# A change to a kernel

A Trainium2 kernel in raw Bass. Each change is traced through the code before it is run; then its result is given, and at the end why.

## The inputs

From the reference program:

~~~python
kernel_name = 'mk_macaron_d1_jaxref_r8_abf78f'
_drawn_inputs = setup_inputs
def setup_inputs(seed: int=0):
    np.random.seed(seed)
    _w = jnp.asarray
    def _L0_attn_setup():
        import jax, jax.numpy as jnp
        import numpy as np
        D_MODEL = 128
        N_HEADS = 16
        HEAD_DIM = D_MODEL // N_HEADS
        SCALE = HEAD_DIM ** (-0.5)
        MIN_VAL = jnp.finfo(jnp.float32).min
        def _split_heads(y):
            B, T, _ = y.shape
            return y.reshape(B, T, N_HEADS, HEAD_DIM).transpose(0, 2, 1, 3)
        key = jax.random.key(seed)
        ks = jax.random.split(key, 7)
        B, T = (1, 256)
        s = D_MODEL ** (-0.5)
        return {'x': jax.random.normal(ks[0], (B, T, D_MODEL), dtype=jnp.float32), 'Wq': jax.random.normal(ks[1], (D_MODEL, D_MODEL), dtype=jnp.float32) * s, 'Wk1': jax.random.normal(ks[2], (D_MODEL, D_MODEL), dtype=jnp.float32) * s, 'Wk2': jax.random.normal(ks[3], (D_MODEL, D_MODEL), dtype=jnp.float32) * s, 'Wv': jax.random.normal(ks[4], (D_MODEL, D_MODEL), dtype=jnp.float32) * s, 'Wo': jax.random.normal(ks[5], (D_MODEL, D_MODEL), dtype=jnp.float32) * s, 'lambda_logit': jnp.zeros((N_HEADS,), dtype=jnp.float32)}
    _L0_attn_in = _L0_attn_setup()
    def _L0_ffn_setup():
        import jax, jax.numpy as jnp
        import numpy as np
        B, S, H, F, E = (4, 256, 128, 512, 8)
        key = jax.random.key(seed)
        ks = jax.random.split(key, 8)
        s = 1.0 / np.sqrt(H)
        sf = 1.0 / np.sqrt(F)
        return {'x': jax.random.normal(ks[0], (B, S, H), jnp.float32), 'wr': jax.random.uniform(ks[1], (H, E), jnp.float32, -s, s), 'br': jax.random.uniform(ks[2], (E,), jnp.float32, -s, s), 'w1': jax.random.uniform(ks[3], (E, H, F), jnp.float32, -s, s), 'b1': jax.random.uniform(ks[4], (E, F), jnp.float32, -s, s), 'w2': jax.random.uniform(ks[5], (E, F, H), jnp.float32, -sf, sf), 'b2': jax.random.uniform(ks[6], (E, H), jnp.float32, -sf, sf)}
    _L0_ffn_in = _L0_ffn_setup()
    _d = {'L0_attn_x': _L0_attn_in['x'], 'L0_attn_Wq': _L0_attn_in['Wq'], 'L0_attn_Wk1': _L0_attn_in['Wk1'], 'L0_attn_Wk2': _L0_attn_in['Wk2'], 'L0_attn_Wv': _L0_attn_in['Wv'], 'L0_attn_Wo': _L0_attn_in['Wo'], 'L0_attn_lambda_logit': _L0_attn_in['lambda_logit'], 'L0_ffn_wr': _L0_ffn_in['wr'], 'L0_ffn_br': _L0_ffn_in['br'], 'L0_ffn_w1': _L0_ffn_in['w1'], 'L0_ffn_b1': _L0_ffn_in['b1'], 'L0_ffn_w2': _L0_ffn_in['w2'], 'L0_ffn_b2': _L0_ffn_in['b2']}
    _x0 = _d['L0_attn_x']
    _d['L0_attn_x'] = jax.random.normal(jax.random.fold_in(jax.random.key(seed), 1), (4, 512, 128), dtype=_x0.dtype)
    del _x0
    return _d
def setup_inputs(seed=0):
    import zlib
    import numpy as np
    out = dict(_drawn_inputs(seed))
    spreads = {'L0_attn_lambda_logit': (0.0, 0.612)}
    factors = {'L0_ffn_b1': 2.761}
    for name, (base, spread) in spreads.items():
        noise = np.random.default_rng([zlib.crc32(name.encode()), seed]).standard_normal(out[name].shape)
        drawn = base * np.exp(spread * noise) if base else spread * noise
        out[name] = jnp.asarray(drawn.astype(out[name].dtype))
    for name, factor in factors.items():
        out[name] = (out[name] * factor).astype(out[name].dtype)
    return out
~~~

## The kernel

This version passes the check below. Parts that the changes do not touch are left out, as marked.

~~~python
from contextlib import ExitStack
import concourse.bass as bass
from concourse import mybir
ALU = mybir.AluOpType
ACT = mybir.ActivationFunctionType
AX = mybir.AxisListType
F32 = mybir.dt.float32
BF16 = mybir.dt.bfloat16
I32 = mybir.dt.int32
U32 = mybir.dt.uint32
P = 128
BATCH, SEQ, D = 4, 512, 128
NBLK = BATCH * SEQ // P
BPB = SEQ // P
HEADS, HD = 16, 8
E, F = 8, 512
# ... lines 17 to 20 left out
MASKED = -3.0e38
LAMBDA_MIN = 1e-30
# ... lines 23 to 28 stand in the diff
COPY_OF = [0, 1, 1]
def group_of(t):
    return max(k for k in range(len(GROUPS)) if FIRST[k] <= t)
ROW = D + 1
# ... lines 33 to 35 left out
TERMS = len(Q_PARTS)
ROWS = TERMS * HD
PARTS = 3
QPB = HEADS // 4
NQ = BATCH * QPB
# ... lines 41 to 47 left out
STACKS = 5
# ... lines 49 to 53 left out
T_AT = [40, 41, 42, 44, 45, 46]
U_AT = [t + 2 for t in T_AT]
# ... lines 56 to 62 stand in the diff
OUT_PROJ, ROUTE_NORM, ROUTE_SCORE, ROUTE_RANK = OUT_TURN + 2, OUT_TURN + 9, OUT_TURN + 11, OUT_TURN + 19
STEPS = (BATCH - 1) * STEPS_B + ROUTE_RANK + 8
def build(nc, x, wq, wk1, wk2, wv, wo, lam, wr, br, w1, b1, w2, b2, out):
    with ExitStack() as ctx:
        def sb(name, shape, dt=F32):
            return ctx.enter_context(nc.sbuf_tensor(name, shape, dt))
        def sem(name):
            return ctx.enter_context(nc.semaphore(name))
        pair = ctx.enter_context(nc.psum_tensor("pair", [P, 3, 2, 512], F32))
        sums = ctx.enter_context(nc.psum_tensor("sums", [P, 512], F32))
        single = ctx.enter_context(nc.psum_tensor("single", [P, 512], F32))
        bank = [pair[:, k // 2, k % 2, :] for k in range(6)] + [sums[:], single[:]]
        X = sb("X", [P, NBLK, D])
        WT = sb("WT", [P, 5, D])
        wr_sb = sb("wr_sb", [P, E])
        br_sb = sb("br_sb", [P, E])
        B1T = sb("B1T", [P, E * FC])
# ... lines 80 to 83 left out
        auxb = sb("auxb", [P, SEQ], BF16)
# ... lines 85 to 108 left out
        place = sb("place", [P, BATCH, BPB, E])
# ... lines 110 to 123 left out
        tiler = sb("tiler", [P, FIRST[-1]], I32)
# ... lines 125 to 129 left out
        parts = sb("parts", [P, 2, 3, SEQ], BF16)
        stack = sb("stack", [P, STACKS, 3, 2, SEQ], BF16)
# ... lines 132 to 165 left out
        W2 = carve(E * FC * D)
        B2B = carve(E * D)
        assert carved[0] == (E1_SLOTS + 1) * E_SIZE
        W1 = carve(W1_SLOTS * F).rearrange("p (s f) -> p s f", f=F)
        hidT = carve(2 * F).rearrange("p (s c k) -> p s c k", s=2, c=FC)
        ytile = carve(4 * D).rearrange("p (s d) -> p s d", d=D)
        tin = carve(2 * ROW).rearrange("p (s d) -> p s d", d=ROW)
        tinT = carve(2 * P).rearrange("p (s d) -> p s d", d=P)
        carved[0] = E_SIZE
        YG = carve(NBLK * D).rearrange("p (t d) -> p t d", d=D)
        padding = carve(PADS * ROW).rearrange("p (k d) -> p k d", d=ROW)
        wraw = carve(5 * D).rearrange("p (t d) -> p t d", d=D)
        braw = carve(P)[0:E * FC, :]
# ... lines 179 to 195 stand in the diff
        w2_in = sem("w2_in")
        pool_set = sem("pool_set")
        dve_set = sem("dve_set")
        act_set = sem("act_set")
        pe_set = sem("pe_set")
        b2_in = sem("b2_in")
        pad_out = sem("pad_out")
# ... lines 203 to 209 stand in the diff
            sp.dma_start(B2B, b2.rearrange("(a e) h -> a (e h)", a=1).to_broadcast([P, E * D])).then_inc(b2_in, 16)
        def setup_sp(sp):
            for b in range(BATCH):
                sp.dma_start(X[:, b * BPB:(b + 1) * BPB, :], x[b].rearrange("(t p) d -> p t d", p=P)).then_inc(x_in[b], 16)
                if b == 0:
                    sp.dma_start(wr_sb[:], wr).then_inc(route_in, 16)
                    sp.dma_start(br_sb[:], br.rearrange("(a e) -> a e", a=1).to_broadcast([P, E])).then_inc(route_in, 16)
            for t, src in enumerate((wq, wk1, wk2, wv, wo)):
# ... lines 218 to 231 stand in the diff
            if part == 0:
                step(pool.memset(ident[:], 0.0))
                step(pool.memset(mhalf[:], -0.5))
                pool.wait_ge(pool_set, n[0])
# ... lines 236 to 241 stand in the diff
                    step(pool.iota(t[:], pattern=[[k, m]], base=base, channel_multiplier=0,
                                   allow_small_or_imprecise_dtypes=True))
                step(pool.iota(number[:], pattern=[[P, NBLK]], base=0, channel_multiplier=1,
                               allow_small_or_imprecise_dtypes=True))
                pool.wait_ge(pool_set, n[0])
                step(pool.affine_select(out=trib[:], in_=onesb[:], compare_op=ALU.is_gt, fill=0.0, base=0,
# ... lines 248 to 263 stand in the diff
                                        pattern=[[1, E], [-1, E]], channel_multiplier=0))
                assert n[0] == SET_TABLE
            if part == 3:
                step(pool.memset(maskb[:], 0.0))
                step(pool.memset(auxb[:], 1.0))
                step(pool.memset(VE[:].rearrange("p s j a c -> p (s j a) c"), 0.0))
                step(pool.memset(ones9[:], 0.0))
                pool.wait_ge(pool_set, n[0])
                step(pool.affine_select(out=maskb[:], in_=maskb[:], compare_op=ALU.is_ge, fill=MASKED, base=0,
                                        pattern=[[-1, P]], channel_multiplier=1))
# ... lines 274 to 277 left out
                step(pool.affine_select(out=auxb[:], in_=auxb[:], compare_op=ALU.is_ge, fill=0.0, base=PARTS - 1,
                                        pattern=[[0, SEQ]], channel_multiplier=-1))
                pool.wait_ge(pool_set, n[0])
                step(pool.affine_select(out=auxb[:], in_=auxb[:], compare_op=ALU.is_ge, fill=1.0, base=4 * PARTS - 1,
                                        pattern=[[0, SEQ]], channel_multiplier=-1))
                assert n[0] == NSET_POOL
        def setup_dve(v):
            v.wait_ge(pool_set, SET_IDENT)
            v.tensor_copy(identb[:], ident[:]).then_inc(dve_set, 1)
            v.wait_ge(act_set, 1)
# ... lines 288 to 293 left out
        def setup_act(a):
            a.wait_ge(small_in, 16 * 7)
            a.activation(lamt[:, 1, :], lamt[:, 0, :], ACT.Exp, scale=-1.0).then_inc(act_set, 1)
            a.wait_ge(pe_set, 1)
            for t in range(3):
                a.copy(WT[:, t, :].rearrange("k (g d h) -> k g d h", h=2, d=HD),
                       bank[6][:, t * D:(t + 1) * D].rearrange("k (g h d) -> k g d h", h=2, d=HD))
            a.copy(WT[:, 3, :], bank[6][:, 3 * D:4 * D])
            a.copy(WT[:, 4, :], bank[7][:, 0:D])
            a.copy(B1T[:], bank[7][:, D:D + E * FC]).then_inc(act_set, 1)
        def setup_pe(pe):
            pe.wait_ge(small_in, 16 * 7)
            for t in range(5):
                pe.transpose(bank[6 + t // 4][:, (t % 4) * D:(t % 4 + 1) * D], wraw[:, t, :], ident[:])
            last = pe.transpose(bank[7][:, D:D + E * FC], braw[:], ident[0:E * FC, 0:E * FC])
            last.then_inc(pe_set, 1)
# ... lines 310 to 344 left out
        class Routing:
            def __init__(self, tag, norm, first):
# ... lines 347 to 354 left out
                self.rank = sem(f"{tag}_rank")
                self.sum = sem(f"{tag}_sum")
                self.seen = sem(f"{tag}_seen")
                self.place = sem(f"{tag}_place")
# ... lines 359 to 362 left out
                self.scattered = [sem(f"{tag}_scattered{k}") for k in range(2)]
            def part(self, b):
# ... lines 365 to 374 left out
            def score_dve(self, v, b, s, src):
                v.tensor_tensor(rsc[:, s], src[:, 0:BPB * E].rearrange("p (j e) -> p j e", e=E),
                                br_sb[:].rearrange("p (a e) -> p a e", a=1).to_broadcast([P, BPB, E]), ALU.add).then_inc(self.rsc, 1)
# ... lines 378 to 395 left out
            def rank_pe(self, pe, b, o):
                pe.wait_ge(self.oh, b + 1)
                pe.wait_ge(self.seen, b + 1)
                r = o[:, 0:BPB * E].rearrange("p (j e) -> p j e", e=E)
                pe.matmul(r, onesb[:], seen[:, self.part(b):self.part(b) + 1, :].to_broadcast([P, BPB, E]),
                          start=True, stop=False, skip_group_check=True)
                for j in range(BPB - 1):
                    pe.matmul(r[:, j + 1:, :], onesb[:], OH[:, b * BPB + j:b * BPB + j + 1, :].to_broadcast([P, BPB - 1 - j, E]),
                              start=False, stop=False, skip_group_check=True)
                return pe.matmul(r, trib[:], OH[:, b * BPB:(b + 1) * BPB, :], start=False, stop=True, skip_group_check=True)
            def place_dve(self, v, b, s, src):
                v.tensor_tensor(place[:, s], src[:, 0:BPB * E].rearrange("p (j e) -> p j e", e=E),
                                over_blocks(ereg), ALU.add).then_inc(self.place, 1)
            def seen_dve(self, v, b, s):
                v.wait_ge(self.sum, b + 1)
                v.tensor_tensor(seen[:, self.part(b), :], seen[:, self.part(b), :], seenf[:, s, :], ALU.add).then_inc(self.seen, 1)
            def picked_dve(self, v, b, s):
                v.wait_ge(self.place, b + 1)
                v.tensor_tensor(place[:, s], place[:, s], OH[:, b * BPB:(b + 1) * BPB, :], ALU.mult).then_inc(self.picked, 1)
            def slot_dve(self, v, b, s):
                v.wait_ge(self.picked, b + 1)
                v.tensor_reduce(slot[:, s, :], place[:, s], AX.X, ALU.add).then_inc(self.slot, 1)
# ... lines 418 to 426 stand in the diff
                    pool.indirect_dma_start(out=XS[self.copy_of(b)], out_offset=bass.IndirectOffsetOnAxis(ap=slotu[:, s, j:j + 1], axis=0),
                                            in_=self.norm.xns(b)[:, j, :], in_offset=None).then_inc(self.scattered[self.part(b)], 16)
        def over_e(t):
            return t.rearrange("p (j a) -> p j a", a=1).to_broadcast([P, BPB, E])
        def over_blocks(t):
            return t[:].rearrange("p (a e) -> p a e", a=1).to_broadcast([P, BPB, E])
        count_p = sem("ffn_count")
        table = sem("ffn_table")
        padded = [sem(f"ffn_padded{k}") for k in range(len(GROUPS))]
# ... lines 436 to 445 left out
        gathered = [sem(f"ffn_gathered{b}") for b in range(BATCH)]
        x_d = sem("ffn_x")
        def count_pe(pe, routing, k):
            last = GROUPS[k][-1]
            pe.wait_ge(routing.seen, last + 2)
            pe.matmul(bank[7][:, 256:256 + E], onesb[:], seen[:, routing.part(last), :], start=True, stop=True).then_inc(count_p, 1)
        TABLE_AT = (0, 2, 7, 12)
        TABLE, TABLE_COUNTS = 17, 2
        def table_dve(v, k, part):
            m = TILES[k]
            n = [TABLE * k + TABLE_AT[part]]
            def step(ins):
                ins.then_inc(table, 1)
                n[0] += 1
                v.wait_ge(table, n[0])
            def mid(t, r, c):
                return t.rearrange("p (a e) -> p a e", a=1).to_broadcast([P, r, c])
            def last(t, r, c):
                return t.rearrange("p (j a) -> p j a", a=1).to_broadcast([P, r, c])
            tiles = slice(FIRST[k], FIRST[k] + m)
            if part == 0:
                v.wait_ge(count_p, k + 1)
                step(v.tensor_copy(cnt[:], bank[7][:, 256:256 + E]))
                step(v.tensor_copy(cnti[:, k, :], cnt[:]))
            if part == 1:
                step(v.tensor_scalar(ntile[:], cnt[:], 1.0 / P, (P - 1) / (2.0 * P), ALU.mult, ALU.add))
                step(v.tensor_copy(ntilei[:], ntile[:]))
                step(v.tensor_copy(ntile[:], ntilei[:]))
                step(v.tensor_tensor(cprod[:], tri8[:], mid(ntile[:], E, E), ALU.mult))
                step(v.tensor_reduce(cend[:], cprod[:], AX.X, ALU.add))
            if part == 2:
                step(v.tensor_tensor(cstart[:], cend[:], ntile[:], ALU.subtract))
                step(v.scalar_tensor_tensor(out=shift[:], in0=cstart[:], scalar=-float(P), in1=ereg[:],
                                            op0=ALU.mult, op1=ALU.add))
                step(v.tensor_tensor(tge[:, 0:m, :], last(iot[:, 0:m], m, E), mid(cend[:], m, E), ALU.is_ge))
                step(v.tensor_reduce(texp[:, 0:m], tge[:, 0:m, :], AX.X, ALU.add))
                step(v.tensor_tensor(tone[:, 0:m, :], last(texp[:, 0:m], m, E + 1), mid(e9[:], m, E + 1), ALU.is_equal))
            if part == 3:
                step(v.tensor_tensor(trow[k][:, :, 0:E], last(iot128[:, 0:m], m, E), mid(shift[:], m, E), ALU.add))
                step(v.tensor_tensor(tone[:, 0:m, :], tone[:, 0:m, :], trow[k], ALU.mult))
                step(v.tensor_reduce(trowf[:, 0:m], tone[:, 0:m, :], AX.X, ALU.add))
                step(v.tensor_copy(tiler[:, tiles], trowf[:, 0:m]))
                step(v.tensor_scalar(tilee[:, tiles], texp[:, 0:m], float(E - 1), None, ALU.min))
                assert n[0] == TABLE * (k + 1)
        def pad(eng, k, experts):
            eng.wait_ge(table, TABLE * k + TABLE_COUNTS)
            eng.wait_ge(pad_out, 16)
            for e in experts:
                n = eng.value_load(cnti[0:1, k, e:e + 1], min_val=0, max_val=BATCH * SEQ)
                eng.dma_start(XS[COPY_OF[k]][bass.ds(n + e * REGION, P), :], PAD[e * P:(e + 1) * P, :]).then_inc(padded[k], 16)
        def have_table(eng, t):
            if t in FIRST:
                eng.wait_ge(table, TABLE * (group_of(t) + 1))
        def expert(eng, t):
            return eng.value_load(tilee[0:1, t:t + 1], min_val=0, max_val=E - 1)
        def load_tile(sp, t, routing):
            s, s3, k = t % 2, t % W1_SLOTS, group_of(t)
            have_table(sp, t)
# ... lines 504 to 512 stand in the diff
                sp.wait_ge(home_d, t - 1)
            sp.dma_start(tin[:, s, :], XS[COPY_OF[k]][bass.ds(row, P), :]).then_inc(tin_in[s], 16)
# ... lines 515 to 517 left out
        def turn_in_pe(pe, t):
# ... lines 519 to 522 left out
            pe.transpose(bank[s][:, 0:P], tin[:, s, 0:D], ident[:]).then_inc(tinT_p, 1)
        def up_pe(pe, t):
# ... lines 525 to 529 left out
            for c in range(FC):
                ins = pe.matmul(bank[2 + s][:, c * P:(c + 1) * P], W1[:, s3, c * P:(c + 1) * P], tinT[:, s, :],
# ... lines 532 to 555 left out
        def turned_in_dve(v, t):
            s = t % 2
            v.wait_ge(tinT_p, t + 1)
            if t >= 2:
                v.wait_ge(hid_p, t - 1)
            v.tensor_copy(tinT[:, s, :], bank[s][:, 0:P]).then_inc(tinT_d, 1)
            v.tensor_copy(home[:, t:t + 1], tin[:, s, D:ROW]).then_inc(home_d, 1)
        def result_dve(v, t):
# ... lines 564 to 567 left out
            v.tensor_tensor(ytile[:, t % 4, :], bank[4 + t % 2][:, 0:D], B2B[:, bass.ds(e * D, D)], ALU.add).then_inc(y_d, 1)
# ... lines 569 to 571 left out
            pool.indirect_dma_start(out=YT[COPY_OF[group_of(t)]], out_offset=bass.IndirectOffsetOnAxis(ap=home[:, t:t + 1], axis=0),
                                    in_=ytile[:, t % 4, :], in_offset=None).then_inc(y_out[t % 4], 16)
# ... lines 574 to 588 stand in the diff
            single_p = sem("at_single_filled")
            single_a = sem("at_single_taken")
            loaded = [sem(f"at_loaded{k}") for k in range(STACKS)]
# ... lines 592 to 614 left out
            ob_d = sem("at_ob")
            res_p = sem("at_res")
# ... lines 617 to 622 stand in the diff
                n, r = divmod(g - at, SLOTS)
                return n if r == 0 and 0 <= n < last else None
            def batch_at(g, at, first=0):
                b, r = divmod(g - at, STEPS_B)
                return b if r == 0 and first <= b < BATCH else None
# ... lines 628 to 696 left out
            def taken(eng, *name):
                if name in TAKEN:
                    eng.wait_ge(pair_a, TAKEN[name] + 1)
                else:
                    eng.wait_ge(single_a, SINGLE[name] + 1)
            def done(eng, *name):
                if name in TAKEN:
                    eng.wait_ge(pair_p, TAKEN[name] + 1)
                else:
                    eng.wait_ge(single_p, SINGLE[name] + 1)
# ... lines 707 to 729 left out
            def scores_pe(pe, g):
# ... lines 731 to 736 left out
                if s == 0:
                    pe.wait_ge(loaded[sl], 6 * 16 * (n // STACKS + 1))
# ... lines 739 to 744 left out
            def scores_t_pe(pe, n, s):
# ... lines 746 to 748 left out
                if n == 0 and s == 0:
                    pe.wait_ge(aux_in, 16 * 8)
# ... lines 751 to 809 left out
            def step_pe(pe, g):
# ... lines 811 to 848 left out
                if b is not None:
                    pe.wait_ge(ob_d, QPB * (b + 1))
# ... lines 851 to 862 left out
                if b is not None:
                    routing.norm.pe(pe, b, empty(pe, "rT", b)).then_inc(single_p, 1)
                b = batch_at(g, ROUTE_SCORE)
                if b is not None:
                    taken(pe, "rT", b)
                    routing.score_pe(pe, b, empty(pe, "score", b)).then_inc(single_p, 1)
                b = batch_at(g, ROUTE_RANK)
                if b is not None:
                    routing.rank_pe(pe, b, empty(pe, "rank", b)).then_inc(single_p, 1)
# ... lines 872 to 894 left out
                a.activation(E2C[:, u % T_SLOTS, 0:2 * cols].rearrange("p (b c) -> p b c", b=2), o[:, :, 0:cols],
                             ACT.Exp).then_inc(pair_a, 1)
# ... lines 897 to 913 stand in the diff
                k = 3 * b + t
                a.wait_ge(res_p, k + 1)
                a.copy(parts_of(b, t)[:, 1, :], full_of(b, t)[:]).then_inc(mid_a, 1)
            def v_act(a, b):
                o = filled(a, "v", b)
                if b >= 2:
                    a.wait_ge(ve_p, QPB * (b - 1))
                a.copy(V[:, b % 2], o[:].rearrange("p (j d) -> p j d", d=D)).then_inc(single_a, 1)
            def step_act(a, g):
# ... lines 923 to 982 left out
                if b is not None:
                    o = filled(a, "score", b)
                    if b >= 1:
                        a.wait_ge(routing.rsc, b)
                    a.copy(rs_sb[:], o[:, 0:BPB * E]).then_inc(single_a, 1)
                b = batch_at(g, ROUTE_RANK)
                if b is not None:
                    o = filled(a, "rank", b)
                    if b >= 1:
                        a.wait_ge(routing.place, b)
# ... lines 993 to 1002 left out
            def row(n, r):
# ... lines 1004 to 1007 left out
            def coef_dve(v, n):
                taken(v, "back", n)
                v.reciprocal(rz[:], row(n, 24)).then_inc(coef_s, 1)
                v.wait_ge(coef_s, 2 * n + 1)
                v.tensor_tensor(cr[:], row(n, 8), rz[:], ALU.mult).then_inc(coef_s, 1)
# ... lines 1013 to 1023 left out
            def finish_dve(v, n):
                u = usums_of(n)
                taken(v, "back", u)
                v.tensor_tensor(zz[:], row(n, 8), of_quad(lam1, n), ALU.mult).then_inc(fin_s, 1)
# ... lines 1028 to 1037 left out
            def step_dve(v, g):
# ... lines 1039 to 1065 left out
                if b is not None:
                    if b >= 1:
                        v.wait_ge(routing.scattered[0], 16 * BPB * b)
# ... lines 1069 to 1103 left out
            def rest(eng, b, t):
                taken(eng, "proj", b, t)
                f = full_of(b, t)
                eng.tensor_tensor(f[:], f[:], parts_of(b, t)[:, 0, :], ALU.subtract).then_inc(res_p, 1)
            def low(eng, b, t):
                k = 3 * b + t
                eng.wait_ge(mid_a, k + 1)
                eng.tensor_tensor(parts_of(b, t)[:, 2, :], full_of(b, t)[:], parts_of(b, t)[:, 1, :], ALU.subtract).then_inc(low_p, 1)
# ... lines 1112 to 1118 left out
            def cut_pool(pool, e):
                return pool.affine_select(out=e, in_=e, compare_op=ALU.is_ge, fill=0.0, base=0,
                                          pattern=[[0, 4], [1, P]], channel_multiplier=-1)
# ... lines 1122 to 1127 left out
            def cut_scaled_pool(pool, n, k):
# ... lines 1129 to 1132 left out
                pool.affine_select(out=e, in_=e, compare_op=ALU.is_ge, fill=0.0, base=0, pattern=[[0, m], [1, P]],
                                   channel_multiplier=-1).then_inc(cutc_p, 1)
# ... lines 1135 to 1182 left out
            def step_pool(pool, g):
# ... lines 1184 to 1210 left out
                if b is not None:
                    taken(pool, "out", b)
                    xb = X[:, b * BPB:(b + 1) * BPB, :]
                    pool.tensor_tensor(xb, xb, xo[:].rearrange("p (j d) -> p j d", d=D), ALU.add).then_inc(xadd, 1)
                b = batch_at(g, OUT_PROJ + 3)
                if b is not None:
                    routing.norm.pool(pool, b, 1)
# ... lines 1218 to 1242 stand in the diff
            def max_sp(sp, n):
                taken(sp, "max", n)
                sp.dma_start(MD[n % 2].rearrange("b r (x q) -> (b r x) q", q=P), mT[:, n % 2, :]).then_inc(md_out, 16)
                sp.wait_ge(md_out, 16 * (n + 1))
                for par in range(2):
                    sp.dma_start(stack[64 * par + ROWS:64 * par + ROWS + 2 * PARTS, n % STACKS, 0, :, :].rearrange("r h n -> r (h n)"),
                                 MD[n % 2, par]).then_inc(m_in[n % 2], 16)
            def log_sp(sp, n):
# ... lines 1251 to 1253 left out
                for par in range(2):
                    row = 64 * par + ROWS + 2 * PARTS
                    sp.dma_start(stack[row:row + PARTS, n % STACKS, 0, :, :].rearrange("r h n -> r (h n)"),
                                 LD[n % 2, par]).then_inc(l_in[n % 2], 16)
            def step_sp(sp, g):
                n = quad_at(g, TURN_MAX)
                if n is not None:
                    max_sp(sp, n)
                n = quad_at(g, TURN_LOG)
# ... lines 1263 to 1291 stand in the diff
                    v.wait_ge(x_d, 1)
                    norm.dve_stats(v, 0, 0)
# ... lines 1294 to 1302 left out
            def ahead_pe(pe, t):
                if t == 18:
                    xnT_pe(pe, 0)
                if t in (19, 20, 21):
                    proj_pe(pe, 0, t - 19)
# ... lines 1308 to 1313 stand in the diff
                    middle_act(a, 0, t - 21)
                if t in (19, 20, 21):
# ... lines 1316 to 1329 stand in the diff
                sp.wait_ge(sums_p, NQ - 1)
                load_second(sp)
# ... lines 1332 to 1334 left out
            def dve_part(v):
                routing.start_dve(v)
# ... lines 1337 to 1342 left out
            def pe_part(pe):
                pe.wait_ge(dve_set, 1)
                pe.wait_ge(pool_set, NSET_POOL)
                for g in range(STEPS):
                    step_pe(pe, g)
            return dict(sp=sp_part, pool=pool_part, dve=dve_part, act=act_part, pe=pe_part,
# ... lines 1349 to 1355 stand in the diff
            v.wait_ge(route1.score, b + 1)
            route1.score_dve(v, b, b, bank[2 + b % 2])
# ... lines 1358 to 1363 left out
        def places_dve(v, b):
            v.wait_ge(route1.rank, b + 1)
            route1.place_dve(v, b, b, bank[4 + b % 2])
# ... lines 1367 to 1370 left out
        def first_dve(v):
            route1.start_dve(v)
            v.wait_ge(x_in[0], 16)
            route1.norm.dve_stats(v, 0, 0)
            v.wait_ge(x_in[1], 16)
            route1.norm.dve_stats(v, 1, 1)
            route1.norm.dve_apply(v, 0, 0)
            v.wait_ge(x_in[2], 16)
            route1.norm.dve_stats(v, 2, 2)
            route1.norm.dve_apply(v, 1, 1)
            v.wait_ge(x_in[3], 16)
            route1.norm.dve_stats(v, 3, 3)
            v.wait_ge(route_in, 16 * 2)
# ... lines 1384 to 1392 stand in the diff
            table_dve(v, 0, 1)
            table_dve(v, 0, 2)
# ... lines 1395 to 1403 stand in the diff
                if t + 1 in FFN1:
                    turned_in_dve(v, t + 1)
                if t - 1 in FFN1:
                    result_dve(v, t - 1)
                if 1 <= t <= 4:
                    table_dve(v, 1, t - 1)
                ahead["dve"](v, t)
        def first_pe(pe):
            pe.wait_ge(pool_set, SET_IDENT)
            route1.norm.pe(pe, 0, bank[0]).then_inc(route1.norm.tr, 1)
            pe.wait_ge(route_in, 16 * 2)
            pe.wait_ge(route1.norm.xnT, 1)
            route1.score_pe(pe, 0, bank[2]).then_inc(route1.score, 1)
# ... lines 1417 to 1482 stand in the diff
        def first_sp(sp):
            setup_sp(sp)
# ... lines 1485 to 1492 stand in the diff
                table_dve(v, 2, part)
            v.wait_ge(b2_in, 16 * 2)
            turned_in_dve(v, FFN2[0])
            for t in list(FFN2) + [FFN2[-1] + 1]:
                if t + 1 in FFN2:
                    turned_in_dve(v, t + 1)
                if t - 1 in FFN2:
                    result_dve(v, t - 1)
            for b in range(BATCH):
                residual_dve(v, 2, b)
        def second_pe(pe):
            count_pe(pe, route2, 2)
            pe.wait_ge(w2_in, 16 * 2)
# ... lines 1506 to 1513 left out
        def second_act(a):
            pad(a, 2, range(1, E, 2))
# ... lines 1516 to 1520 left out
        def second_sp(sp):
            pad(sp, 2, range(0, E, 2))
            for t in FFN2:
# ... lines 1524 to 1530 stand in the diff
            sp.wait_ge(out_stored, 16 * BATCH)
        block = ctx.enter_context(nc.Block())
        @block.sync
        def _(sp):
            first_sp(sp)
            attn["sp"](sp)
            second_sp(sp)
        @block.gpsimd
        def _(pool):
            first_pool(pool)
            attn["pool"](pool)
            second_pool(pool)
        @block.vector
        def _(v):
            first_dve(v)
            attn["dve"](v)
# ... lines 1547 to 1574 left out
~~~

## The check

Each version is built for the chip and then run in the instruction-level simulator with its race detector on. The run must end, and the outputs must be finite and agree with the reference within bounds. A version can fail by a data race, a semaphore race, a deadlock, NaN or inf, wrong values, a read of memory that it has not written, or a refusal by the build. The simulator fills memory that was never written with NaN and refuses most reads of bytes that still belong to an earlier tile.

## Change 1, to the kernel above

~~~diff
--- before.py
+++ after.py
@@ -23,6 +23,7 @@
 REGION = BATCH * SEQ + P
 SPARE = E * REGION
 PADS = 2 * E - 1
+SPARE_AT = [SPARE + E * P, SPARE, SPARE]
 GROUPS = [[0], [1, 2, 3], [0, 1, 2, 3]]
 TILES = [BPB * len(batches) + E - 1 for batches in GROUPS]
 FIRST = [sum(TILES[:k]) for k in range(len(GROUPS) + 1)]
@@ -56,7 +57,7 @@
 USUM_AT = [45, 47, 48, 49]
 LOAD_AHEAD = 6
 FINISH = 2 * SLOTS + BACK + 2
-RESIDUAL = 4
+RESIDUAL = 6
 NEXT_NORM, NEXT_PROJ, NEXT_V = 12, (18, 23, 26), 29
 STEPS_B = QPB * SLOTS
 OUT_TURN = FINISH + STEPS_B - SLOTS + 2
@@ -179,17 +180,19 @@
         assert carved[0] <= 2 * E_SIZE
         carved[0] = 0
         xn_1 = carve(BATCH * BPB * ROW).rearrange("p (s j d) -> p s j d", s=BATCH, j=BPB)
+        parts_3 = xn_1.rearrange("p s j d -> p (s j d)")[:, 0:PARTS * SEQ // 2].bitcast(BF16).rearrange("p (k n) -> p k n", k=PARTS)
         xnT_1 = carve(BATCH * SEQ).rearrange("p (s c) -> p s c", s=BATCH)
         tge = carve(max(TILES) * E).rearrange("p (t e) -> p t e", e=E)
         tone = carve(max(TILES) * (E + 1)).rearrange("p (t e) -> p t e", e=E + 1)
         trow = [carve(TILES[k] * (E + 1)).rearrange("p (t e) -> p t e", e=E + 1) for k in range(2)] + [trow_2[:]]
         assert carved[0] <= E_SIZE
-        XS = [nc.dram_tensor(f"rows_by_expert{k}", [SPARE + E * P, ROW], F32, kind="Internal").ap() for k in range(2)]
+        XS = [nc.dram_tensor(f"rows_by_expert{k}", [SPARE + (PADS if k == 0 else E) * P, ROW], F32, kind="Internal").ap()
+              for k in range(2)]
+        PAD = XS[0][SPARE:SPARE + PADS * P, :]
         YT = [nc.dram_tensor(f"rows_by_token{k}", [BATCH * SEQ + PADS * P, D], F32, kind="Internal").ap() for k in range(2)]
         KD = nc.dram_tensor("stacks", [3, BATCH, TERMS, D, SEQ], BF16, kind="Internal").ap()
         MD = nc.dram_tensor("maxima", [2, 2, 2 * PARTS, 2 * SEQ], BF16, kind="Internal").ap()
         LD = nc.dram_tensor("logarithms", [2, 2, PARTS, 2 * SEQ], BF16, kind="Internal").ap()
-        PAD = nc.dram_tensor("pad_rows", [PADS * P, ROW], F32, kind="Internal").ap()
         x_in = [sem(f"x_in{b}") for b in range(BATCH)]
         route_in = sem("route_in")
         small_in = sem("small_in")
@@ -203,7 +206,7 @@
         aux_in = sem("aux_in")
         spare_zero = sem("spare_zero")
         out_stored = sem("out_stored")
-        SET_IDENT, SET_ROUTE, SET_PAD, SET_TABLE, NSET_POOL = 3, 8, 10, 18, 27
+        SET_IDENT, SET_PAD, SET_ROUTE, SET_TABLE, NSET_POOL = 3, 5, 10, 18, 27
         def load_second(sp):
             sp.dma_start(W2.rearrange("p (e c h) -> p e c h", e=E, c=FC),
                          w2.rearrange("e (c p) h -> p e c h", p=P)).then_inc(w2_in, 16)
@@ -218,14 +221,12 @@
                 sp.dma_start(wraw[:, t, :], src).then_inc(small_in, 16)
             sp.dma_start(lamt[:, 0, :], lam.rearrange("(a e) -> a e", a=1).to_broadcast([P, HEADS])).then_inc(small_in, 16)
             sp.dma_start(braw[:], b1.rearrange("e (c p) -> (e c) p", p=P)).then_inc(small_in, 16)
-            sp.wait_ge(pool_set, SET_PAD)
-            sp.dma_start(PAD.rearrange("(k p) d -> p k d", p=P), padding).then_inc(pad_out, 16)
             load_second(sp)
-            sp.wait_ge(pad_out, 16)
-            for k in range(2):
-                sp.dma_start(XS[k][SPARE:SPARE + (PADS - E) * P, :], PAD[E * P:PADS * P, :]).then_inc(spare_zero, 16)
+        def spare_rows(eng):
+            eng.wait_ge(pad_out, 16)
+            eng.dma_start(XS[1][SPARE:SPARE + (PADS - E) * P, :], PAD[E * P:PADS * P, :]).then_inc(spare_zero, 16)
         def setup_pool(pool, part):
-            n = [(0, SET_IDENT, SET_ROUTE, SET_TABLE)[part]]
+            n = [(0, SET_PAD, SET_ROUTE, SET_TABLE)[part]]
             def step(ins):
                 n[0] += 1
                 return ins.then_inc(pool_set, 1)
@@ -236,6 +237,10 @@
                 step(pool.affine_select(out=ident[:], in_=ident[:], compare_op=ALU.not_equal, fill=1.0, base=0,
                                         pattern=[[-1, P]], channel_multiplier=1))
                 assert n[0] == SET_IDENT
+                step(pool.memset(padding[:, :, 0:D], 0.0))
+                step(pool.iota(padding[:, :, D:ROW], pattern=[[P, PADS], [0, 1]], base=BATCH * SEQ, channel_multiplier=1,
+                               allow_small_or_imprecise_dtypes=True))
+                assert n[0] == SET_PAD
             if part == 1:
                 step(pool.memset(onesb[:], 1.0))
                 for t, base, k, m in ((em8, -8, 1, E), (ereg, 0, REGION, E)):
@@ -248,16 +253,12 @@
                                         pattern=[[1, P]], channel_multiplier=-1))
                 assert n[0] == SET_ROUTE
             if part == 2:
-                step(pool.memset(padding[:, :, 0:D], 0.0))
-                step(pool.iota(padding[:, :, D:ROW], pattern=[[P, PADS], [0, 1]], base=BATCH * SEQ, channel_multiplier=1,
-                               allow_small_or_imprecise_dtypes=True))
-                assert n[0] == SET_PAD
                 step(pool.memset(tri8[:], 1.0))
                 for t, base, k, m in ((e9, 0, 1, E + 1), (iot, 0, 1, max(TILES)), (iot128, 0, P, max(TILES))):
                     step(pool.iota(t[:], pattern=[[k, m]], base=base, channel_multiplier=0,
                                    allow_small_or_imprecise_dtypes=True))
                 for k in range(len(GROUPS)):
-                    step(pool.iota(trow[k][:, :, E:E + 1], pattern=[[-P, TILES[k]], [0, 1]], base=SPARE + (TILES[k] - 1) * P,
+                    step(pool.iota(trow[k][:, :, E:E + 1], pattern=[[-P, TILES[k]], [0, 1]], base=SPARE_AT[k] + (TILES[k] - 1) * P,
                                    channel_multiplier=0, allow_small_or_imprecise_dtypes=True))
                 pool.wait_ge(pool_set, n[0])
                 step(pool.affine_select(out=tri8[:], in_=tri8[:], compare_op=ALU.is_ge, fill=0.0, base=0,
@@ -418,9 +419,10 @@
             def slotu_dve(self, v, b, s):
                 v.wait_ge(self.slot, b + 1)
                 v.tensor_copy(slotu[:, s, :], slot[:, s, :]).then_inc(self.slotu, 1)
-            def scatter_pool(self, pool, b, s):
+            def number_pool(self, pool, b):
                 pool.wait_ge(self.norm.xn, b + 1)
                 pool.tensor_copy(self.norm.xns(b)[:, :, D], number[:, b * BPB:(b + 1) * BPB]).then_inc(self.numbered, 1)
+            def scatter_pool(self, pool, b, s):
                 pool.wait_ge(self.numbered, b + 1)
                 pool.wait_ge(self.slotu, b + 1)
                 for j in range(BPB):
@@ -504,9 +506,10 @@
             if t == FIRST[k]:
                 part = routing.part(GROUPS[k][-1])
                 sp.wait_ge(padded[k], 16 * E)
-                sp.wait_ge(spare_zero, 16 * 2)
+                if k >= 1:
+                    sp.wait_ge(spare_zero, 16)
                 sp.wait_ge(routing.scattered[part], 16 * BPB * len(GROUPS[k]))
-            row = sp.value_load(tiler[0:1, t:t + 1], min_val=0, max_val=SPARE + (E - 1) * P)
+            row = sp.value_load(tiler[0:1, t:t + 1], min_val=0, max_val=SPARE_AT[k] + (E - 2) * P)
             e = expert(sp, t)
             if t >= 2:
                 sp.wait_ge(tinT_p, t - 1)
@@ -574,15 +577,15 @@
         def given_back(eng, k):
             for s in range(4):
                 eng.wait_ge(y_out[s], 16 * ((FIRST[k + 1] + 3 - s) // 4))
-        def gather_sp(sp, k, b):
-            sp.dma_start(YG[:, b * BPB:(b + 1) * BPB, :],
+        def gather(eng, k, b):
+            eng.dma_start(YG[:, b * BPB:(b + 1) * BPB, :],
                          YT[COPY_OF[k]][b * SEQ:(b + 1) * SEQ, :].rearrange("(t p) d -> p t d", p=P)).then_inc(gathered[b], 16)
         def residual_dve(v, times, b):
             v.wait_ge(gathered[b], 16 * times)
             xb = X[:, b * BPB:(b + 1) * BPB, :]
             v.scalar_tensor_tensor(out=xb, in0=YG[:, b * BPB:(b + 1) * BPB, :], scalar=0.5, in1=xb,
                                    op0=ALU.mult, op1=ALU.add).then_inc(x_d, 1)
-        def attention(routing):
+        def attention(routing, routing1):
             norm = Norm("at", lambda b: xn_a[:], lambda b: xnT_a[:])
             pair_p = sem("at_pair_filled")
             pair_a = sem("at_pair_taken")
@@ -617,6 +620,7 @@
             mid_a = sem("at_mid")
             low_p = sem("at_low")
             kd_out = [sem(f"at_kd_out{k}") for k in range(2)]
+            kd0_out = [sem(f"at_kd0_out{t}") for t in range(3)]
             xadd = sem("at_xadd")
             scales = (SCALE, 1.0, 1.0)
             def quad_at(g, at, last=NQ):
@@ -897,17 +901,24 @@
             def xnT_act(a, b):
                 a.copy(xnT_a[:], filled(a, "xnT", b)[:]).then_inc(single_a, 1)
             fulls = [full, oT, obT]
-            parts_3 = stack[:, STACKS - 1].rearrange("p t h n -> p (t h) n")
             def parts_of(b, t):
-                return parts_3[:, 0:PARTS, :] if (b, t) == (0, 2) else parts[:, (3 * b + t) % 2]
+                if b == 0:
+                    return parts[:, t] if t < 2 else parts_3
+                return parts[:, (3 * (b - 1) + t) % 2]
             def full_of(b, t):
                 return fulls[t] if b == 0 else full
             def proj_act(a, b, t):
-                k = 3 * b + t
+                k = 3 * (b - 1) + t
                 o = filled(a, "proj", b, t)
-                if k >= 3:
+                if k >= 2:
                     a.wait_ge(kd_out[k % 2], 3 * 16 * (k // 2))
-                    a.wait_ge(low_p, k)
+                elif k >= 0:
+                    a.wait_ge(kd0_out[k], 3 * 16)
+                if b >= 1:
+                    a.wait_ge(low_p, 3 * b + t)
+                if (b, t) == (0, 2):
+                    for part in range(2):
+                        a.wait_ge(routing1.scattered[part], 16 * BPB * len(GROUPS[part]))
                 a.mul(parts_of(b, t)[:, 0, :], o[:], scales[t])
                 a.mul(full_of(b, t)[:], o[:], scales[t]).then_inc(single_a, 1)
             def middle_act(a, b, t):
@@ -1218,25 +1229,29 @@
                 b = batch_at(g, ROUTE_RANK + 5)
                 if b is not None:
                     done(pool, "rT", b)
+                    routing.number_pool(pool, b)
                     routing.scatter_pool(pool, b, 1)
+            def store_part(eng, b, t, n):
+                eng.wait_ge(low_p, 3 * b + t + 1)
+                term = {3: 0, 2: 3, 1: 5}[n]
+                src = (parts_of(b, t)[:, 3 - n, :].rearrange("p (a n) -> p a n", a=1).to_broadcast([P, n, SEQ]) if t == 0
+                       else parts_of(b, t)[:, 0:n, :])
+                eng.dma_start(KD[t, b, term:term + n, :, :].rearrange("m r n -> r m n"), src).then_inc(
+                    kd0_out[t] if b == 0 else kd_out[(3 * (b - 1) + t) % 2], 16)
             def store_sp(sp, b, t):
-                k = 3 * b + t
-                sp.wait_ge(low_p, k + 1)
-                term = 0
                 for n in (3, 2, 1):
-                    src = (parts_of(b, t)[:, 3 - n, :].rearrange("p (a n) -> p a n", a=1).to_broadcast([P, n, SEQ]) if t == 0
-                           else parts_of(b, t)[:, 0:n, :])
-                    sp.dma_start(KD[t, b, term:term + n, :, :].rearrange("m r n -> r m n"), src).then_inc(kd_out[k % 2], 16)
-                    term += n
-            def load_sp(sp, n, terms=(0, 1, 2)):
+                    store_part(sp, b, t, n)
+            def load_sp(sp, n, terms=(0, 1, 2), pars=(0, 1)):
                 b, q = divmod(n, QPB)
                 if n >= STACKS:
                     done(sp, "t", n - STACKS, len(UNITS) - 1)
-                if q == 0:
-                    sp.wait_ge(kd_out[0], 3 * 16 * ((3 * b + 4) // 2))
-                    sp.wait_ge(kd_out[1], 3 * 16 * ((3 * b + 3) // 2))
+                if q == 0 and b >= 1:
+                    sp.wait_ge(kd_out[0], 3 * 16 * ((3 * b + 1) // 2))
+                    sp.wait_ge(kd_out[1], 3 * 16 * (3 * b // 2))
                 for t in terms:
-                    for par in range(2):
+                    if n == 0:
+                        sp.wait_ge(kd0_out[t], 3 * 16)
+                    for par in pars:
                         sp.dma_start(stack[64 * par:64 * par + ROWS, n % STACKS, t, :, :],
                                      KD[t, b, :, (q * 2 + par) * 2 * HD:(q * 2 + par + 1) * 2 * HD, :].rearrange("m (d h) n -> m d (h n)", h=2)
                                      ).then_inc(loaded[n % STACKS], 16)
@@ -1263,29 +1278,22 @@
                 if n is not None:
                     log_sp(sp, n)
                 n = quad_at(g + LOAD_AHEAD, 0)
-                if n is not None and n >= QPB:
+                if n is not None and n >= 3:
                     load_sp(sp, n)
                 for t in range(3):
                     b = batch_at(g + STEPS_B, NEXT_PROJ[t] + 4, 1)
                     if b is not None:
                         store_sp(sp, b, t)
-            def aux_sp(sp):
-                sp.wait_ge(pool_set, NSET_POOL)
-                for par in range(2):
-                    for t in (1, 2):
-                        for h in range(2):
-                            row, src = 64 * par + ROWS, 3 * PARTS * (t - 1)
-                            sp.dma_start(stack[row:row + 3 * PARTS, :, t, h, :],
-                                         auxb[src:src + 3 * PARTS, :].rearrange("r (a n) -> r a n", a=1)
-                                         .to_broadcast([3 * PARTS, STACKS, SEQ])).then_inc(aux_in, 16)
+            def aux_rows(eng, k):
+                par, t, h = k // 4, 1 + k // 2 % 2, k % 2
+                row, src = 64 * par + ROWS, 3 * PARTS * (t - 1)
+                eng.wait_ge(pool_set, NSET_POOL)
+                eng.dma_start(stack[row:row + 3 * PARTS, :, t, h, :],
+                              auxb[src:src + 3 * PARTS, :].rearrange("r (a n) -> r a n", a=1)
+                              .to_broadcast([3 * PARTS, STACKS, SEQ])).then_inc(aux_in, 16)
             def ahead_sp(sp, t):
-                if t == 14:
-                    given_back(sp, 0)
-                    gather_sp(sp, 0, 0)
-                if t in (25, 26, 27):
-                    store_sp(sp, 0, t - 25)
-                if t in (28, 29):
-                    load_sp(sp, 0, (t - 28,))
+                if t in (26, 27, 28, 29):
+                    store_part(sp, 0, *((0, 1), (1, 2), (2, 2), (2, 1))[t - 26])
             def ahead_dve(v, t):
                 if t == 16:
                     residual_dve(v, 1, 0)
@@ -1308,6 +1316,11 @@
                 if t == 22:
                     v_pe(pe, 0)
             def ahead_act(a, t):
+                if 5 <= t < 13:
+                    aux_rows(a, t - 5)
+                if t == 13:
+                    given_back(a, 0)
+                    gather(a, 0, 0)
                 if t == 18:
                     xnT_act(a, 0)
                 if t in (21, 22, 23):
@@ -1316,14 +1329,16 @@
                     proj_act(a, 0, t - 19)
                 if t == 22:
                     v_act(a, 0)
+                if 23 <= t < 28:
+                    store_part(a, 0, *((0, 3), (0, 2), (1, 3), (1, 1), (2, 3))[t - 23])
+                if t in (28, 29):
+                    load_sp(a, 0, (0,), (t - 28,))
             def sp_part(sp):
-                load_sp(sp, 0, (2,))
+                load_sp(sp, 0, (1, 2))
                 given_back(sp, 1)
                 for b in range(1, BATCH):
-                    gather_sp(sp, 1, b)
-                load_sp(sp, 1)
-                aux_sp(sp)
-                for n in range(2, QPB):
+                    gather(sp, 1, b)
+                for n in range(1, 3):
                     load_sp(sp, n)
                 for g in range(STEPS):
                     step_sp(sp, g)
@@ -1349,7 +1364,7 @@
                         ahead=dict(sp=ahead_sp, pool=ahead_pool, dve=ahead_dve, act=ahead_act, pe=ahead_pe))
         route1 = Routing("f1", Norm("f1", lambda b: xn_1[:, b], lambda b: xnT_1[:, b]), 1)
         route2 = Routing("f2", Norm("f2", lambda b: xn_r[:], lambda b: xnT_r[:]), BATCH)
-        attn = attention(route2)
+        attn = attention(route2, route1)
         ahead = attn["ahead"]
         FFN1, FFN2 = range(FIRST[0], FIRST[2]), range(FIRST[2], FIRST[3])
         def experts_dve(v, b):
@@ -1384,9 +1399,9 @@
             v.wait_ge(pool_set, SET_ROUTE)
             experts_dve(v, 0)
             places_dve(v, 0)
+            table_dve(v, 0, 0)
             route1.norm.dve_apply(v, 2, 2)
             experts_dve(v, 1)
-            table_dve(v, 0, 0)
             places_dve(v, 1)
             route1.norm.dve_apply(v, 3, 3)
             v.wait_ge(pool_set, SET_TABLE)
@@ -1395,9 +1410,9 @@
             table_dve(v, 0, 3)
             experts_dve(v, 2)
             places_dve(v, 2)
-            turned_in_dve(v, 0)
             experts_dve(v, 3)
             places_dve(v, 3)
+            turned_in_dve(v, 0)
             setup_dve(v)
             v.wait_ge(b2_in, 16)
             for t in list(FFN1) + [FFN1[-1] + 1]:
@@ -1417,66 +1432,72 @@
             route1.norm.pe(pe, 1, bank[1]).then_inc(route1.norm.tr, 1)
             pe.wait_ge(pool_set, SET_ROUTE)
             route1.rank_pe(pe, 0, bank[4]).then_inc(route1.rank, 1)
+            count_pe(pe, route1, 0)
             pe.wait_ge(route1.norm.xnT, 2)
             route1.score_pe(pe, 1, bank[3]).then_inc(route1.score, 1)
-            count_pe(pe, route1, 0)
             route1.norm.pe(pe, 2, bank[0]).then_inc(route1.norm.tr, 1)
             route1.rank_pe(pe, 1, bank[5]).then_inc(route1.rank, 1)
-            pe.wait_ge(table, TABLE_COUNTS)
-            setup_pe(pe)
             pe.wait_ge(route1.norm.xnT, 3)
             pe.wait_ge(route1.rsc, 1)
             route1.score_pe(pe, 2, bank[2]).then_inc(route1.score, 1)
             route1.norm.pe(pe, 3, bank[1]).then_inc(route1.norm.tr, 1)
+            pe.wait_ge(table, TABLE_COUNTS)
+            setup_pe(pe)
             pe.wait_ge(route1.place, 1)
             route1.rank_pe(pe, 2, bank[4]).then_inc(route1.rank, 1)
             pe.wait_ge(route1.norm.xnT, 4)
             pe.wait_ge(route1.rsc, 2)
             route1.score_pe(pe, 3, bank[3]).then_inc(route1.score, 1)
-            pe.wait_ge(w2_in, 16)
             turn_in_pe(pe, 0)
+            pe.wait_ge(route1.place, 2)
+            route1.rank_pe(pe, 3, bank[5]).then_inc(route1.rank, 1)
             for t in list(FFN1) + [FFN1[-1] + 1]:
                 if t < 2:
                     pe.wait_ge(route1.rsc, 3 + t)
                 if t in FFN1:
                     up_pe(pe, t)
                 if t == 0:
-                    pe.wait_ge(route1.place, 2)
-                    route1.rank_pe(pe, 3, bank[5]).then_inc(route1.rank, 1)
                     pe.wait_ge(act_set, 2)
                     count_pe(pe, route1, 1)
                 if t + 1 in FFN1:
                     turn_in_pe(pe, t + 1)
+                if t == 1:
+                    pe.wait_ge(w2_in, 16)
                 if 1 <= t <= 2:
                     pe.wait_ge(route1.place, 2 + t)
                 if t - 1 in FFN1:
                     down_pe(pe, t - 1)
                 ahead["pe"](pe, t)
         def first_act(a):
+            a.wait_ge(pool_set, SET_PAD)
+            a.wait_ge(x_in[BATCH - 1], 16)
+            a.dma_start(PAD.rearrange("(k p) d -> p k d", p=P), padding).then_inc(pad_out, 16)
             for b in range(BATCH):
                 a.wait_ge(route1.norm.tr, b + 1)
                 route1.norm.act(a, b, bank[b % 2])
-                if b == 2:
-                    setup_act(a)
+                if b == 1:
                     pad(a, 0, range(1, E, 2))
+            setup_act(a)
             for t in FFN1:
                 gelu_act(a, t)
-                if t == 4:
-                    pad(a, 1, range(1, E, 2))
+                if 1 <= t <= 4:
+                    pad(a, 1, [2 * t - 1])
                 ahead["act"](a, t)
         def first_pool(pool):
             setup_pool(pool, 0)
+            setup_pool(pool, 1)
             route1.norm.pool(pool, 0, 0)
-            setup_pool(pool, 1)
             route1.norm.pool(pool, 1, 1)
             setup_pool(pool, 2)
+            route1.number_pool(pool, 0)
             route1.norm.pool(pool, 2, 2)
             route1.norm.pool(pool, 3, 3)
             route1.scatter_pool(pool, 0, 0)
-            route1.scatter_pool(pool, 1, 1)
-            setup_pool(pool, 3)
-            route1.scatter_pool(pool, 2, 2)
-            route1.scatter_pool(pool, 3, 3)
+            for b in range(1, BATCH):
+                route1.number_pool(pool, b)
+                route1.scatter_pool(pool, b, b)
+                if b == 1:
+                    setup_pool(pool, 3)
             for t in FFN1:
                 give_back_pool(pool, t)
                 ahead["pool"](pool, t)
@@ -1485,8 +1506,10 @@
             pad(sp, 0, range(0, E, 2))
             for t in FFN1:
                 load_tile(sp, t, route1)
-                if t == 5:
-                    pad(sp, 1, range(0, E, 2))
+                if t == 3:
+                    spare_rows(sp)
+                if 4 <= t <= 7:
+                    pad(sp, 1, [2 * t - 8])
                 ahead["sp"](sp, t)
         def second_dve(v):
             for part in range(4):
@@ -1524,7 +1547,7 @@
                 load_tile(sp, t, route2)
             given_back(sp, 2)
             for b in range(BATCH):
-                gather_sp(sp, 2, b)
+                gather(sp, 2, b)
             for b in range(BATCH):
                 sp.wait_ge(x_d, BATCH + b + 1)
                 sp.dma_start(out[b].rearrange("(t p) d -> p t d", p=P), X[:, b * BPB:(b + 1) * BPB, :]).then_inc(out_stored, 16)
~~~

### Trace

1. Hunks in order.
 - `SPARE_AT`: per-group base of spare rows. `RESIDUAL` 4→6.
 - `parts_3` moves from `stack[:, 4]` to a BF16 view of `xn_1`.
 - `XS[0]` grows to `SPARE + 15*128` rows and `PAD` becomes a view of its tail.
 - `SET_*` are renumbered; the padding memset and iota move into part 0.
 - The PAD store goes from SP to ACT; `spare_rows` writes only `XS[1]`, `spare_zero` 32→16.
 - `number_pool` is split from `scatter_pool`.
 - `load_tile` bounds change. `kd0_out[t]` is new, with a new buffer for batch 0's third part.
 - `store_part`, `load_sp(pars)`, `aux_rows` on ACT; gather 0 on ACT.
 - The first_* engine orders change, and pads are spread over tiles.

2. Do the set counts agree? Part 0 has memset ident, memset mhalf, affine_select = 3, then two padding steps = 5 = `SET_PAD`. Part 1 starts at 5 and ends at 10: onesb, two iotas, number, trib = 5, matching the old 3→8. Part 2 starts at 10 and has tri8, three iotas, three trow iotas and a tri8 select, up to 18 = `SET_TABLE`; the old one ran 8→10→18, so eight remain. Part 3 runs 18→27. The start tuple `(0, SET_PAD, SET_ROUTE, SET_TABLE)` fits. The old part 1 began at `SET_IDENT`, and its waits use n[0], so those thresholds follow.

3. Does `padding` overlap something live early? `carved[0] = E_SIZE` places YG, padding and wraw in the second region, padding written at start by Pool as before, only earlier. YG takes 16*128 words, padding is disjoint from it, and later W1/hidT users are printed elsewhere in carve order. W2 and B2B are the first carves before `assert carved[0] == (E1_SLOTS + 1) * E_SIZE`. The old `setup_sp` waited pad_out before W1 loads only in SP order: `load_second(sp)` came after the PAD dma was issued, without completion. Where W2 lies relative to padding is hidden by the left-out carve start at lines 132-165; the old order issued W2's load after the PAD dma began, with no wait, so W2 likely does not overlap padding. W1 and the tiles, `tin` included, come after W2 in the area, and may overlap nothing of E_SIZE+... only if E1_SLOTS separates them. In the old code `load_second` was followed by `wait_ge(pad_out, 16)`; the new code drops this wait on SP.

4. What does SP do next in `first_sp`? Line 1485 is left out, then `pad(sp, 0, ...)`, which waits table and pad_out. Any load W1 before it would be the left-out line. After `pad`, `load_tile` follows the pad_out wait, so W1 and tin writes come after padding was read. The wait is thus regained.

5. PAD store on ACT: waits SET_PAD and x_in[3], then dma into `XS[0][16384+..]`. REGION = 2048+128 = 2176, SPARE = 8*2176 = 17408; PAD covers rows 17408..19327. Group 0 pads write `n + e*2176` for 128 rows: the maximum e=7 gives n+15232+128 ≤ 17408, below PAD. SP and ACT sources are `PAD[e*P:(e+1)*P]`, e<8. The spare tiles of group 0 start at `SPARE + 8*128` and use PAD 8..14, seven tiles. Same DRAM tensor, disjoint rows. The dynamic slice `bass.ds(n + e*REGION, P)` on XS[0] carries bounds n≤2048, so at e=7 the last row is 17407.

6. Are the spare indices right? `trow[k][E]` = SPARE_AT + (m-1)*P - P*t. Group 0 m = 4+7 = 11. Tile t real count T between 4 and 11; spare tiles t=T..10 use rows SPARE_AT + (10-t)*128, index 0..6 for t=10..4. Maximum used is SPARE_AT + 6*128, matching `(E - 2) * P` = 6*128. With SPARE_AT[0]=17408+1024, the last row is 18432+768+127 = 19327, inside 19328. Groups 1 and 2: real tiles are at least 12 and 16, spares at most 7. XS[1] has SPARE+8*128 rows; spare_rows fills 7 tiles. Home values: PAD iota gives BATCH*SEQ + k*128 + p; spare k 8..14 for XS[0] equals the former copy. Distinct YT rows remain.

7. Group 0 loads no longer wait spare_zero; its spare rows come from the PAD store itself. `load_tile(0)` on SP follows `pad(sp,0)` which waits pad_out 16 on SP. That closes. For k≥1, `spare_rows` is issued at t==3 on SP, and k=1's first tile is t=11. Group 2 uses XS[1] too, and SP's earlier wait stands.

8. Pads of group 1: `table_dve(v,1,t-1)` for t 1..4, counts after part 0 at t=1. ACT `pad(a,1,[2t-1])` at t=1..4 gives 1,3,5,7, waiting table ≥ 17+2. That count needs DVE iteration t=1 with count_p≥2, PE's t==0, `seen` for all batches plus `act_set` 2. ACT at t=1 follows gelu_act(1); DVE iteration 1 performs turned_in(2) and result(0). result(0) needs down(0), which needs gelu 0; done. turned_in(2) waits `hid_p` 1 and PE turn_in 2 at iteration 1. PE iteration 1 up(1), turn_in(2), w2 wait, place 3, down(0). No dependence on gelu(1) beyond ACT's earlier step. SP pads at t=4..7: 0,2,4,6. SP at t=4 needs load progress and, for its pad, table ≥ 17+2. Total 8 pads, `16*E`. Fine.

9. The `table` increments: wait 19 on ACT at t=1 while DVE increments onward; monotone one-engine counter with per-step waits.

10. `setup_act` now runs after all four norm copies and after pad(a,0). setup_pe is issued before rank 2; it writes banks 6 and 7, where `count_pe` 0 used bank 7; `wait_ge(table, 2)` precedes setup_pe. PE then needs no ACT setup until act_set 2 at t=0. ACT norm b=2 needs transposes 2, issued prior to setup_pe; b=3 likewise. `pad(a,0)` at b==1 waits table≥2: DVE `table_dve(0,0)` now sits after places 0 and waits count_p 1; PE count 0 follows rank 0 and waits `seen` ≥ last+2 = 2. seen increments: start 1, then batch 0's seen_dve, within places_dve (left-out lines). ACT b=1 norm is before the pad, and PE count precedes wait xnT 2. PE `norm.pe(1)` precedes rank 0. No cycle: seen_dve(0) awaits `sum`, raised on DVE itself before it (left-out lines); Pool after part 2 executes number_pool(0) waiting xn 1, satisfied by dve_apply 0.

11. Does Pool order cycle with DVE? DVE experts 0 waits SET_ROUTE; Pool part 1 comes before norm.pool(0). Pool norm.pool(0) may supply the `rstd` DVE's apply waits on; DVE waits forward only. DVE apply 2 needs norm.pool(2), after number_pool(0), which needs xn≥1 from apply 0, earlier on DVE. Fine. norm.pool(3) before scatter 0. DVE's `SET_TABLE` wait follows apply 3; part 2 is earlier. Good.

12. number_pool(0) writes `xn_1[:,0,:,D]` while PE reads columns 0:D: disjoint. The `number` iota is waited by `pool_set` n[0] in part 1. `numbered` counts b+1 in order.

13. DVE end: experts 3 and places 3 precede turned_in 0. places 3 waits rank 4: PE issues turn_in 0 into bank[0], then waits place 2, rank 3 in bank[5]. turn_in_pe(0) waits tin_in, whose load waits scattered[0] of batch 0; Pool scatter 0 waits slotu 1. Satisfied. rank 3 waits oh 4 and seen 4: DVE experts 3 needs score 4, issued prior to turn_in 0. Closed. PE up(0) waits tinT_d 1, after places 3. Closed. place 3/4 waits at t=1,2 for banks 4/5 remain; bank 2/3 rsc waits at 3+t remain.

14. bank[0] for turn_in 0: earlier norm 2 and norm 3 in bank 0/1 were read by ACT; wait xnT 4 precedes. Good. down_pe(0) needs W2: wait w2_in 16 at t==1, before down(0). Good. DVE B2B: b2_in.

15. Batch 0 parts: `parts[:, 0]`, `parts[:,1]`, parts_3. parts_3 covers 3*512 bf16 = 768 words of `xn_1`, 4*129 = 516 words per batch, so batches 0 and 1. Readers: scatters of batches 0 and 1, and PE transposes. The new wait in proj_act for (0,2) is scattered[0]≥64 and scattered[1]≥192, all batches. First write is ACT there. PE reads of xn_1 preceded tr, which ACT waited. Shape `[P, 3, 512]`, slice of 768 fp32 → bitcast 1536. DVE writes of xn_1 precede the scatter.

16. tge/tone/trow_0/1 are beyond xnT_1 and disjoint from it. But E1 slot 1 users, E_SIZE, remain: `carved[0] <= E_SIZE` holds the region. Does W2/E area overlap xn_1? E1's first slot holds E_1 of attention (E buffers) later; attention's exponent buffer at slot 0 is written from step 17 on.

17. Question: does the attention's E write overlap parts_3 while SP still reads it? parts_3 stores are at t=28, 29 on SP (`(2,2)`, `(2,1)`) and t=27 `(2,3)` — list on ACT ends `(1,3),(1,1),(2,3)`, SP `(0,1),(1,2),(2,2),(2,1)`; each t gets 3,2,1 exactly. kd0_out[2] reaches 48. load_sp(0,(1,2)) waits kd0_out[1], [2] ≥48 before loading stack 0. scores_pe waits loaded[0] ≥ 96, all six loads: par 0/1 for t=0 on ACT at 28, 29 plus four on SP. So the first E write follows scores, follows the stores completing. VE and other step-0 users do not touch slot 0. ACT's `E` writes wait pair_p. Closed for exponents.

18. kd counts: proj k=0 (b=1,t=0) parts[:,0] waits kd0_out[0]; k=1 parts[:,1] waits kd0_out[1]. k≥2: k=2 uses kd_out[0] ≥ 48*1, k=0's store. k=3: kd_out[1] 48. load q=0 b=1: kd_out[0] ≥ 48*2 (k=0,2), kd_out[1] ≥ 48*1. b=3: `(3*3+1)//2=5`, `9//2=4`; k=0..8. Matches. `full` reuse waits low_p ≥ 3b+t; middle likewise. Batch 0's fulls are distinct, so no wait needed there.

19. KD reads across par on ACT: load_sp(a,0,(0,),(par,)) waits kd0_out[0]≥48, with SP's `(0,1)` at t=26. Does SP reach t=26? SP load_tile 26 is gated by earlier PE work, forward only. ACT at 28 after gelu 28; load_tile 26 needs tinT_p 25. No cycle. SP store at t=26 waits low_p 1, computed by DVE/Pool around t 21-23. load_tile(27..29) follow `(1,2)`, `(2,2)` waits: low_p 2, 3 from Pool/DVE `low` needing middle_act at t=23 on ACT. ACT proj 2 at 21 waits all scattered, done. ACT store at t=23 waits low_p 1: `low` eng after mid_a 1 (ACT t=21), engines' own ahead steps are left out. At t=25 ACT waits low_p 2, t=27 low_p 3. If low were placed at Pool/DVE ahead t=25-27, DVE iteration depends on PE on gelu; formerly SP stored at 25..27 and could run ahead, ACT not. `result_dve(t-1)` at DVE iteration t needs gelu t-1. So a `low` for part 0 at DVE iteration t'≤24 is reachable while ACT is stuck after gelu 23.

20. stack[4] previously held parts_3; now aux_rows may write all STACKS on ACT at t=5..12 with wait NSET_POOL. The eight values k: par k//4, t 1 or 2, h. aux_in total 128. Part 3 of Pool follows scatter 1. Rows 64*par+24..32 are disjoint from the K loads. Does `stack` have another early writer, a zero fill? None printed. The SP old order had aux after load_sp(1); disjoint rows.

21. x_in[3] wait, gather 0 on ACT at t=13: given_back(0) waits y_out for tiles 0..10: s=0: (11+3)//4=3; give_back for tile 10 needs y of DVE iteration 11, not ACT 13+. YG overlap with wraw/padding none. Residual at DVE t=16 waits gathered[0] 16. YG lies in slot 1 onward, as before. y_out is a shared counter: s=3 asks 16*((11+0)//4)=32, i.e. tiles 3, 7. Tile 11 (group 1) also increments y_out[3], and could be in flight with tile 7.

22. That shared semaphore: the old SP call at t==14 had the same pattern, with tile 11's scatter reusing ytile slot 3; result_dve(11) must wait y_out[3] for tile 7 to reuse ytile, in left-out line. So tile 11 issues after. Closed, provided that line stands.

23. `RESIDUAL` 6 shifts residuals; gathers 1..3 on SP come after given_back(1), before load n=1,2, and load n=3 now comes in steps (`n >= 3`) at g = 3*SLOTS - 6 ≥ 0. SP issues load_sp(0,(1,2)) before given_back. Norm for batch 1 needs x_d at later steps. Fine.

24. Weighing: counts, bounds and reuse close. The riskiest new access is parts_3 over `xn_1`, closed by the `routing1.scattered[part]` waits in `proj_act`. The remaining exposure is ACT's in-order waits against left-out `ahead_pool`/`ahead_dve` placements. The forecast is that it passes.

Verdict before the run: it passes the check (chance of passing: 77 in 100).

### Result

The version failed with a data race.

~~~text
RaceCondition: Single-core race (core 0)
READ(B1T) without proper synchronization with prior op WRITE(B1T) which is Activation instruction #16, but this READ is only synchronized with Activation instructions through #9.
Prior Instruction I-6406 : ACT TensorCopy out=[dt.float32@B1T_set:[[32, 128], [1, 32]]] in=[dt.float32@single_set+128:[[512, 128], [1, 32]]]  update:S[act_set]++1
Current Instruction I-6424 : ACT Activation out=[dt.float32@arena_set+22016:[[29696, 128], [1, 128]]] in=[dt.float32@pair_set+1024:[[3072, 128], [1, 128]], dt.float32@B1T_set:R[Activation_tmp_6422][[32, 128], [1, 1]], 1, 0] func=ActivationFunctionType.Gelu 
~~~

## Trying a fix

The message says that a Gelu on ACT reads `B1T` as its bias while ordered only after Activation instruction #9; the write of `B1T` is #16, the last copy of `setup_act`. Program order on one engine does not order that pair. Before the change `setup_act` ran at `b == 2`, so the norm copy of batch 3 followed it. PE waited for that copy through `route1.norm.xnT` 4 before `turn_in_pe(pe, 0)`, and likely `gelu_act` inherited the order through the tile's chain. The change moved `setup_act(a)` behind all four norm copies, so that chain no longer passes it. A repair must make ACT wait for `act_set` 2, the increment on that write, before the first Gelu. The PE wait for `act_set` 2 already covers `WT`, and the DVE wait for `act_set` 1 covers `lamt`.

~~~diff
--- before.py
+++ after.py
@@ -1479,4 +1479,5 @@
                     pad(a, 0, range(1, E, 2))
             setup_act(a)
+            a.wait_ge(act_set, 2)
             for t in FFN1:
                 gelu_act(a, t)
~~~

`setup_act` increments `act_set` twice, the second time on the copy that writes `B1T`, so the wait for 2 orders every Gelu after it. The wait cannot deadlock: both increments come from earlier ACT instructions, and `setup_pe` needs only the table counts. No count or space total changes. The race stopped the run at an early Gelu, so the moved auxiliary rows, the stores of batch 0 and `parts_3` are still unproved; that is the main risk. Chance of passing: 77 in 100.

The patched version passed the check.

The run confirms that the race is gone and no other fault showed under the check; the patched version was not run on a chip. The patch cures the fault and keeps the moved `setup_act`. The try's "A repair must make ACT wait" is too strict: the kernel before the change passed with no such wait on ACT. The forecast's "`setup_pe` needs only the table counts" is false: it also has `pe.wait_ge(small_in, 16 * 7)`. The old chain's last link rests on left-out lines, as "likely" says.

## Why change 1 failed

The rule comes from the message: program order on ACT alone does not order a read after a write. Before the change, a later norm copy's signal, waited for by PE, stood in for `B1T`'s own. Harm on a chip is unclear: the Trainium skill's VectorE page reports a stale ScalarE accumulator output read as the next op's `scale`, but this copy-to-bias pair and its timing are not run.

The trace in hindsight. Step 10 went wrong. It noted "`setup_act` now runs after all four norm copies and after pad(a,0)", asked about bank 7 and whether the engines could wait on each other for ever, and found "No cycle". It never asked what orders the writes of `setup_act` before later reads on ACT's own queue.

The step even recorded that PE needs `act_set` 2 only "at t=0", without placing that wait after `up_pe(pe, t)`, too late to order the first Gelu. Asking which signal had covered the copy before the move would have led to `xnT` 4.

Step 24 named `parts_3` as the riskiest access and left ACT's own write-then-read unlisted. The checks of the `SET_*`, spare-row and `kd0_out` counts recount correctly, except that step 5 first writes 16384 where `SPARE` is 17408. Step 20's rows "64*par+24..32" are also wrong: `store_part` fills terms 0 to 5, so `ROWS` is 6*8 = 48 and the auxiliary rows are 64*par+48..56, still clear of the K loads. Step 4 calls line 1485 left out, but it stands in the diff and is the `pad(sp, 0, ...)` call itself. Step 3's "first carves" is not shown, since lines 132 to 165 are left out. Step 18's "middle likewise" is wrong if it means `low_p`: the printed `middle_act` waits only for `res_p`. Step 19 puts `load_tile(27)` after the `(1,2)` store, but `ahead["sp"](sp, t)` runs after the `load_tile` of the same `t`, so that load comes first. None of these slips bears on the race. The patched version passed, so the check found no second fault behind it.

To carry over. When a change moves a block of writes later on an engine's queue, list each buffer it writes that any engine, its own included, reads later, and find, ahead of the read, a semaphore wait whose signal comes from that write or from a later compute instruction or drain of the writing engine, directly or through a chain of waits, or for the engine's own reads such a wait or an explicit drain between the write and the read; a later instruction's signal that covered it before may now come ahead of the block.
